# A change to a kernel

A Trainium2 kernel in raw Bass. Each change is traced through the code before it is run; then its result is given, and at the end why.

## The kernel

This version passes the check below. Parts that the changes do not touch are left out, as marked.

~~~python
import math
from contextlib import ExitStack
import concourse.bass as bass
from concourse import mybir
F32 = mybir.dt.float32
BF16 = mybir.dt.bfloat16
F16 = mybir.dt.float16
I16 = mybir.dt.int16
I32 = mybir.dt.int32
ALU = mybir.AluOpType
ACT = mybir.ActivationFunctionType
X_AXIS = mybir.AxisListType.X
P = 128
N_NODES = 12500
N_EDGES = 200000
D = 64
H = 4
HID = 128
LAT = 32
TILES = -(-N_NODES // P)
TAIL = N_NODES - (TILES - 1) * P
NPAD = TILES * P
C = 4
GE = P * C
SLOTS = 8
ROUNDS = -(-N_EDGES // (GE * SLOTS))
GROUPS = ROUNDS * SLOTS
FULL_GROUPS = N_EDGES // GE
EDGE_TAIL_P = (N_EDGES - FULL_GROUPS * GE) // C
TB = 7
BLOCKS = TILES // TB
HALF = TB * P // 2
NEG_SLOPE = 0.2
# ... lines 34 to 40 stand in the diff
STEPS = KT // TB
CHUNK = 8
CHUNKS = KT * P // CHUNK
PER_TILE = P // CHUNK
WIDE_ROW = TILES * CHUNK
COLS = GROUPS * C
# ... lines 47 to 52 stand in the diff
UNIT = (TILES + 1) * LAT
assert STEPS * TB == KT and 2 * STEPS == BLOCKS and sum(PIECES) == TILES and WIDE_ROW % 2 == 0
assert PAIRS * 2 * TB == TILES and SLOTS % 4 == 0 and SLOTS & (SLOTS - 1) == 0 and (N_EDGES - FULL_GROUPS * GE) % C == 0
class Chain:
    def __init__(self, eng, sem):
        self.eng, self.sem, self.base, self.it, self.per, self.n = eng, sem, 0, 0, 0, 0
# ... lines 59 to 61 left out
        self.it, self.per, self.n = it, per, 0
# ... lines 63 to 67 left out
        self.base, self.it, self.per, self.n = per, it, per, 0
# ... lines 69 to 71 left out
        self.it, self.per, self.n = 0, 0, 0
def build(nc, x, edge_attr, src_r, dst_r, dst_b, src_c, dst_c, w, out):
    ctx = ExitStack()
    with ctx:
        def sb(name, shape, dt=F32):
            return ctx.enter_context(nc.sbuf_tensor(name, shape, dt))
        def sem(name):
            return ctx.enter_context(nc.semaphore(name))
# ... lines 80 to 86 stand in the diff
            dict(name="sage4", parts=3, n=D, row=3 * D),
        ]
        slots_free = {parts: sem(f"slots_free_{parts}") for parts in (1, 3)}
        gathered = {parts: [sem(f"gathered_{parts}_{s}") for s in range(SLOTS)] for parts in (1, 3)}
        for ps in passes:
            dt = F32 if ps["parts"] == 1 else BF16
            ps["table"] = nc.dram_tensor(f"table_{ps['name']}", (NPAD, ps["row"]), dt, kind="Internal").ap()
            ps["table_tiles"] = ps["table"].rearrange("(t p) w -> p t w", p=P)
            ps["slots_free"], ps["gathered"] = slots_free[ps["parts"]], gathered[ps["parts"]]
            if ps["parts"] == 1:
                for key in ("first_hot", "first_agg", "first_acc", "rest_hot", "rest_agg", "rest_acc"):
                    ps[key] = sem(f"{key}_{ps['name']}")
# ... lines 99 to 106 stand in the diff
        step_sem = {key: sem(key) for key in step_users}
        def block_count(key, name, b):
            return b + (step_users[key].index(name) * BLOCKS + 1)
        tables_before, xp_before, stored = [], [], PAIRS
# ... lines 111 to 117 stand in the diff
        pair_hot, pair_agg, pair_acc = sem("pair_hot"), sem("pair_agg"), sem("pair_acc")
        piece_loaded = [sem(f"piece_loaded_{j}") for j in range(len(PIECES))]
# ... lines 120 to 128 left out
        rows_free, rows_cut, messages_ready = sem("rows_free"), sem("rows_cut"), sem("messages_ready")
        hot_in, hot_distance = sem("hot_in"), sem("hot_distance")
# ... lines 131 to 137 stand in the diff
        prep_t, span_in, span_red = sem("prep_t"), sem("span_in"), sem("span_red")
# ... lines 139 to 147 left out
        product_read = sem("product_read")
# ... lines 149 to 164 stand in the diff
        NODE = sb("NODE", [P, TILES])
# ... lines 166 to 168 left out
        IDENT = sb("IDENT", [P, P])
        ZEROS = sb("ZEROS", [P, GATW], BF16)
        ZERO = ZEROS[:, 0:P]
# ... lines 172 to 174 left out
        dstb = arena(2 * GE, dt=I32).rearrange("p (a e) -> p a e", a=2)
        gat_slots = arena(SLOTS * C * GAT_ROW)
# ... lines 177 to 179 left out
        onehot_h = [onehots[:, q, :].bitcast(BF16)[:, 0:C * P].rearrange("p (c v) -> p c v", c=C) for q in range(2)]
# ... lines 181 to 191 stand in the diff
        RING = arena(6272, dt=BF16, at=RING_AT).rearrange("p (b v) -> p b v", b=TILES)
        SRC16 = arena((COLS + ROUND_COLS) // 2, dt=I16, at=INDEX_AT)
        taken[0] = 0
        STAGE = arena(TILES * P, dt=BF16)
        MARKS = arena(8 * 512, dt=BF16)
        IOTA16 = arena(WIDE_ROW // 2, dt=F16)
# ... lines 198 to 216 left out
        TARGETS = sb("TARGETS", [P, STEPS + 1])
        INFO = sb("INFO", [P, 2], I32)
        GAINS = sb("GAINS", [P, STEPS], I32)
        rangev = sb("rangev", [P, 2 * H])
        WIDE = sb("WIDE", [P, 1], I32)
        big = sb("big", [P, TB * H * D])
# ... lines 223 to 230 stand in the diff
            slots = slots if ps["parts"] == 1 else slots.bitcast(BF16)
            ps["buf"] = slots.rearrange("p (s c w) -> p s c w", s=SLOTS, c=C)
            if k + 1 < len(passes) and passes[k + 1]["parts"] == 3:
                ps["rows"] = table_rows[:, 0:TB * passes[k + 1]["row"]].rearrange("p (t w) -> p t w", t=TB)
# ... lines 235 to 244 left out
        used = [0]
# ... lines 246 to 252 stand in the diff
        max_mask, max_ones, max_new = early(P, GE), early(P, P), early(P, H)
# ... lines 254 to 266 left out
        MST = sb("MST", [P, 2, D])
        CV = sb("CV", [P, D])
        Web = sb("Web", [P, D])
        epsb = sb("epsb", [P, 1])
# ... lines 271 to 290 left out
        ps_gat = ps_exp_all[:, 64:64 + TB * D]
        ps_exp = ps_exp_all[:, 0:C * 2 * H].rearrange("p (c k) -> p c k", c=C)
        def units(lo, cols):
            return ARENA[:, lo * UNIT:lo * UNIT + (TILES + 1) * cols].rearrange("p (t k) -> p t k", k=cols)
# ... lines 295 to 300 stand in the diff
            (att[:, 1, :], w["L0_gnn_att_dst"].rearrange("h d -> (h d)").partition_broadcast(D)),
# ... lines 302 to 323 left out
        def upper_halves(ap):
            dims = ["a", "b", "c", "d"][:len(ap.shape) - 1]
            lead = " ".join(dims[:-1] + [""]) if len(dims) > 1 else ""
            last = dims[-1]
# ... lines 328 to 331 left out
        def wide(eng):
            return eng.value_load(WIDE[0:1, 0:1], min_val=0, max_val=1)
        def settle(eng):
            eng.sem_inc(waits_passed, 1)
# ... lines 336 to 373 left out
        def cold_rounds(eng, turns, r0, cold_round):
            gain, share, base, first, upto = turns
# ... lines 376 to 379 left out
            first, upto = eng.snap(first, min_val=0, max_val=ROUNDS), eng.snap(upto, min_val=0, max_val=ROUNDS)
# ... lines 381 to 403 left out
        def _(sp):
            for dst, src in const_loads:
                sp.dma_start(dst, src).then_inc(loaded, 16)
            def feed(k):
                ps = passes[k]
                order = full_order[k]
                def load_dst(s, g):
                    sp.wait_ge(dstb_free, g + 1)
                    sp.dma_start(dstb[:, s % 2, :], dst_b[bass.ds(g, 1), :].rearrange("a e -> (a e)").partition_broadcast(P)).then_inc(dstb_loaded[s % 2], 16)
# ... lines 413 to 446 stand in the diff
                sp.dma_start(src_raw, src_c).then_inc(raw_loaded, 16)
# ... lines 448 to 451 left out
                sp.dma_start(RANGES[0:1, :], ranges.rearrange("p k -> (p k)").unsqueeze(0)).then_inc(ranges_loaded, 16)
# ... lines 453 to 470 left out
            def feed_dense(k):
                ps = passes[k]
                row, before = ps["row"], tables_before[k - 1]
                half = len(PIECES) // 2
                if ps["name"] == "dev":
                    sp.wait_ge(build_over, 1)
                    for q in range(2):
# ... lines 478 to 480 left out
                        sp.dma_start(XP_flat[:, :], ps["nodes"][:, q * SRC_HALF * row:(q + 1) * SRC_HALF * row]).then_inc(xp_loaded, 16)
# ... lines 482 to 487 left out
                per = 2 if passes[k - 1]["name"] in STORING else 1
                def load_nodes(e, c):
# ... lines 490 to 502 stand in the diff
            with sp.Fori(0, PAIRS) as b:
# ... lines 504 to 522 left out
        def _(pool):
# ... lines 524 to 532 left out
            pool.iota(big[:, 0:GROUPS], [[1, GROUPS]], base=0, channel_multiplier=0, allow_small_or_imprecise_dtypes=True).then_inc(group_numbers, 1)
# ... lines 534 to 550 left out
            def gather_all(k):
                ps, order = passes[k], full_order[k]
                pool.wait_ge(table_done, 16 * tables_before[k])
                with pool.Fori(0, ROUNDS) as i:
                    for s in range(SLOTS):
                        pool.wait_ge(ps["slots_free"], i * SLOTS + (order * GROUPS + s + 1))
                        pool.wait_ge(idx_loaded[s], i * 16 + (order * ROUNDS * 16 + 16))
                        settle(pool)
                        gather(ps, s)
            def gather_cold(k):
                ps = passes[k]
                pool.wait_ge(table_done, 16 * tables_before[k])
                with pool.Fori(0, pool.value_load(INFO[0:1, 1:2], min_val=1, max_val=ROUNDS)) as i:
                    for s in range(SLOTS):
                        pool.reg_add(taken_slots, taken_slots, 1)
                        pool.wait_ge(ps["slots_free"], pool.snap(taken_slots, min_val=1, max_val=8 * GROUPS))
# ... lines 567 to 590 left out
        def node_tensor(pe, k, b):
# ... lines 592 to 596 left out
            if ps["name"] == "gat":
                for j in range(2 * TB):
                    last = pe.transpose(ps_turn[:, j * P:(j + 1) * P], big[:, j * P:(j + 1) * P], IDENT[:, :])
# ... lines 600 to 602 left out
            for j in range(TB):
                last = pe.transpose(ps_turn[0:kdim, j * P:(j + 1) * P], big[:, j * kdim:(j + 1) * kdim], IDENT[:, :])
# ... lines 605 to 609 left out
            for q in range(2):
                last = pe.matmul(ps_hid[:, 512 * q:512 * q + HALF], wa[:, :], bigT[0:kdim, q * HALF:(q + 1) * HALF], start=True, stop=True)
            last.then_inc(step_sem["hidden"], 1)
            pe.wait_ge(step_sem["relued"], block_count("relued", ps["name"], b))
            for j in range(TB):
                last = pe.matmul(ps_out[:, j * m:(j + 1) * m], hid[:, j * P:(j + 1) * P], wb[:, :], start=True, stop=True)
            last.then_inc(step_sem["product"], 1)
        def gat_product(pe, b):
            pe.wait_ge(step_sem["copied"], block_count("copied", "gat", b))
# ... lines 619 to 621 left out
            for j in range(TB):
                for q in range(2):
                    last = pe.matmul(ps_gat[:, j * D:(j + 1) * D], bigT[:, (2 * j + q) * P:(2 * j + q + 1) * P], MST[:, q, :],
                                     start=(q == 0), stop=(q == 1))
            last.then_inc(step_sem["product"], 1)
        @block.tensor
        def _(pe):
# ... lines 629 to 644 left out
            for k in range(2):
                last = pe.matmul(ps_agg[:, 0:D], biasb[:, k, :], Wl[:, k, :], start=(k == 0), stop=(k == 1))
            last.then_inc(prep_t, 1)
# ... lines 648 to 650 left out
            with pe.Fori(0, PAIRS) as b:
                pe.wait_ge(score_in, b + 1)
                settle(pe)
                for q in range(2):
                    for j in range(TB):
                        last = pe.transpose(ps_turn[0:D, q * 1024 + j * P:q * 1024 + (j + 1) * P],
                                            big[:, (q * TB + j) * D:(q * TB + j + 1) * D], IDENT[:, :])
                    last.then_inc(score_t, 1)
                for q in range(2):
                    pe.wait_ge(score_c, b * 2 + (q + 1))
                    for j in range(q * TB, (q + 1) * TB):
                        last = pe.matmul(ps_out[:, j * 2 * H:(j + 1) * 2 * H], bigT[0:D, j * P:(j + 1) * P], Wa[:, :], start=True, stop=True)
                last.then_inc(score_mm, 1)
# ... lines 664 to 666 left out
            def pass_tensor(k):
                ps = passes[k]
                gat = ps["name"] == "gat"
                n, parts, buf = ps["n"], ps["parts"], ps["buf"]
                hots = [onehot[0], onehot[1], onehot_rest] if parts == 1 else [onehot_h[0], onehot_h[1], onehot_rest_h]
                def aggregate(hot, s, done):
                    sums = ps_sums[hot]
                    if gat:
# ... lines 675 to 681 stand in the diff
                        for q in range(parts):
                            if gat:
                                lhs, rhs = hots[hot][:, c, :], msg[:, s % 2, c, :]
                            elif parts == 1:
# ... lines 686 to 692 stand in the diff
                    count = pe.snap(rest, min_val=1, max_val=GROUPS * TILES)
# ... lines 694 to 705 left out
                def expand(g, lo, hi):
# ... lines 707 to 709 left out
                    with pe.Fori(lo, hi) as t:
# ... lines 711 to 713 left out
                        for c in range(C):
                            for q in range(3):
                                last = pe.matmul(ps_exp[:, c, :], nodehot[:, c * P:(c + 1) * P],
                                                 VALS[:, bass.ds(t, 1), q, :].rearrange("p a k -> p (a k)"),
                                                 start=False, stop=False)
                        last.then_inc(expand_done, 1)
                    pe.matmul(ps_exp_all[:, 0:C * 2 * H], ZERO[:, :], ZERO[:, 0:C * 2 * H],
                              start=False, stop=True).then_inc(expand_open, 1)
                def one_round(i):
                    for s in range(SLOTS):
                        g = i * SLOTS + s
                        load_spans(pe, spans, s, g)
                        last = (s - 1) % SLOTS, *last_span(pe, spans, s)
# ... lines 727 to 729 left out
                        further_tiles(*last)
                        if gat:
                            fill(6)
                            pe.wait_ge(messages_ready, g * 2 + 2)
                            settle(pe)
                            pe.wait_ge(ps["first_hot"], g + 2)
# ... lines 736 to 744 stand in the diff
                            pe.wait_ge(ps["first_acc"], g + 1)
# ... lines 746 to 749 left out
                pe.wait_ge(pass_open, full_order[k] + 1)
# ... lines 751 to 756 left out
                def dense(b, late=None):
# ... lines 758 to 760 left out
                    if gat:
                        pe.wait_ge(step_sem["copied"], block_count("copied", "gat", b))
# ... lines 763 to 768 left out
            def build_tensor():
# ... lines 770 to 774 left out
                def count(c, marks, opens, closes):
                    for q in range(2):
                        at = (c % 2) * 1024 + q * 512
                        last = pe.matmul(ps_turn[:, at:at + WIDE_ROW // 2], marks[:, 0:P], marks[:, P + q * (WIDE_ROW // 2):P + (q + 1) * (WIDE_ROW // 2)],
                                         start=opens, stop=closes)
                    return last
                with pe.Fori(0, CHUNKS // 4) as i:
                    pe.reg_load(bounds, RANGES[0:1, bass.ds(i * 8, 8)])
                    for c in range(4):
                        pairs = pe.snap(bounds[2 * c + 1], min_val=0, max_val=COLS // 2)
                        at = (c % 2) * 2048
# ... lines 786 to 801 left out
                        count(c, MARKS[:, at + 1024:at + 2048], False, True).then_inc(chunk_done, 1)
# ... lines 803 to 805 left out
            def dense_unit(k, t, u, srcs):
                ps = passes[k]
                n = 3 * ps["n"]
                XP = XP_flat[:, 0:srcs * n].rearrange("p (b w) -> p b w", b=srcs)
                for half in range(2):
# ... lines 811 to 813 left out
                    for j in pieces:
                        pe.wait_ge(piece_loaded[j], u * 16 + (16 * pieces_before(k, j) + 16))
                        settle(pe)
                        for b in range(PIECE_AT[j], PIECE_AT[j] + PIECES[j]):
                            last = pe.matmul(ps_dense[half][:, 0:n], RING[:, b, :], XP[:, b, :],
                                             start=(b == PIECE_AT[pieces[0]]), stop=(j == pieces[-1] and b == PIECE_AT[j] + PIECES[j] - 1))
                        last.then_inc(piece_used[j], 1)
            def pass_dense(k):
                ps = passes[k]
                n, buf, row = ps["n"], ps["buf"], ps["row"]
                dev = ps["name"] == "dev"
                def cold_round(r):
                    pe.reg_add(arrived, arrived, 16 * C)
                    for s in range(SLOTS):
                        lo, hi = load_four(pe, spans, s, r * SLOTS + s)
# ... lines 829 to 874 left out
            with pe.If(wide(pe) > 0):
                with pe.Fori(0, GROUPS) as g:
                    pe.wait_ge(max_diag, g + 1)
                    for h in range(H):
                        last = pe.matmul(ps_turn[:, h * GE:(h + 1) * GE], max_ones, max_diags[:, h, :, :].rearrange("p c v -> p (c v)"),
# ... lines 880 to 892 left out
        def _(act):
# ... lines 894 to 900 left out
            act.activation(WSELF[:, :, :], WSELF[:, :, :], ACT.Exp).then_inc(self_exp, 1)
# ... lines 902 to 914 left out
            def node_scalar(k, b, blk):
# ... lines 916 to 932 left out
                act.wait_ge(rows_ready[k + 1], b + 1)
                if name == "sage4":
                    act.dma_start(out[bass.ds(blk * (TB * P), TB * P), :].rearrange("(t p) d -> p t d", p=P),
                                  X[:, bass.ds(blk * TB, TB), :]).then_inc(out_done, 16)
# ... lines 937 to 939 left out
                if name in STORING:
                    source, cols = ps["rows"], nxt["row"] // 3
                    act.wait_ge(table_done, b * 32 + tables_before[k] * 16)
                    settle(act)
                    for q in range(3):
                        act.activation(source[:, :, q * cols:(q + 1) * cols],
                                       upper_halves(parts_of(TB * cols)[q]).rearrange("p (t k) -> p t k", t=TB), ACT.Copy).then_inc(rows_cut, 1)
                    act.wait_ge(rows_cut, b * 3 + (STORING.index(name) * BLOCKS * 3 + 3))
                    act.sem_inc(rows_free, 1)
                    act.dma_start(nxt["nodes"][:, bass.ds(blk * (TB * nxt["row"]), TB * nxt["row"])], source.rearrange("p t w -> p (t w)")).then_inc(table_done, 16)
                act.dma_start(nxt["table_tiles"][:, bass.ds(blk * TB, TB), :], source).then_inc(table_done, 16)
            def build_scalar():
                stage = act.alloc_register("act_stage")
                act.reg_mov(stage, 0)
                with act.Fori(0, KT) as t:
# ... lines 955 to 957 left out
                    for c in range(PER_TILE):
                        act.wait_ge(chunk_done, t * PER_TILE + (c + 3))
                        settle(act)
                        sums = ps_turn[:, (c % 2) * 1024:(c % 2) * 1024 + 1024].rearrange("p (q k) -> p q k", q=2)[:, :, 0:WIDE_ROW // 2]
                        act.activation(to[:, :, c * CHUNK:(c + 1) * CHUNK].rearrange("p (q b) v -> p q b v", q=2),
                                       sums.rearrange("p q (b v) -> p q b v", v=CHUNK), ACT.Copy).then_inc(chunk_read, 1)
                    act.reg_alu(stage, stage, TILES * P, ALU.bitwise_xor)
            def gat_copy(b, late):
# ... lines 966 to 971 stand in the diff
                    build_scalar()
                elif passes[k]["parts"] == 1:
                    with act.Fori(0, BLOCKS) as b:
                        node_scalar(k, b, b)
                elif passes[k]["name"] == "dev":
                    with act.Fori(0, STEPS) as b:
# ... lines 978 to 984 left out
            act.wait_ge(out_done, 16 * BLOCKS)
        def same(dst, src):
            return nc.vector.tensor_scalar(dst, src, 1.0, None, ALU.mult)
        def node_vector(ve, step, k, split, b, blk):
            ps = passes[k]
            name, acc = ps["name"], acc_of[k]
            def blocked(ap):
                return ap[:, bass.ds(blk * TB, TB), :]
            def view(buf, cols):
                return buf.rearrange("p (t k) -> p t k", t=TB) if cols is None else buf[:, 0:TB * cols].rearrange("p (t k) -> p t k", t=TB)
            def bcast(ap, cols):
                return ap.unsqueeze(2).broadcast_to([P, TB, cols])
            def row(ap, cols=D):
# ... lines 998 to 1012 left out
            def store_parts(cols):
                v = parts_of(TB * cols)
                for q in range(2):
                    step(ve.tensor_tensor(v[q + 1], v[q], upper_halves(v[q]), ALU.subtract))
                ve.sem_inc(rows_ready[k + 1], 1)
            if name in STORING:
                if name != "gat":
                    ve.wait_ge(rows_free, b + (STORING.index(name) * BLOCKS + 2))
            y = view(tmp[:, 0, :], D)
            a = blocked(acc)
# ... lines 1023 to 1030 stand in the diff
                if not isinstance(b, int):
                    ve.wait_ge(step_sem["turned"], block_count("turned", "gat", b) + 1)
                    settle(ve)
                step(same(both[:, :, 0:D], xb))
                step(ve.tensor_tensor(both[:, :, D:2 * D], xb, xb, ALU.mult))
                store_parts(2 * D)
            if name == "dev":
# ... lines 1038 to 1049 left out
                ve.sem_inc(dev_in, 1)
                ve.wait_ge(dev_out, b + 1)
# ... lines 1052 to 1065 stand in the diff
                step(ve.tensor_tensor(y, y, row(b2[:, :]), ALU.add))
                layer_norm(b, y, xb)
                step(same(view(big, D), xb))
                store_parts(D)
            if name == "sage1":
                stack = view(big, 2 * D)
# ... lines 1072 to 1087 left out
            if name == "sage3":
                stack = view(big, 2 * LAT)
# ... lines 1090 to 1097 left out
            if name == "sage4":
# ... lines 1099 to 1102 left out
                ve.sem_inc(rows_ready[k + 1], 1)
        def gat_normalise(ve, step, b):
# ... lines 1105 to 1107 left out
            step(same(deg, a[:, :, GATW - 1]))
            step(ve.tensor_scalar(small[:, 5, 0:TB], deg, 1.0, None, ALU.max))
            step(ve.reciprocal(small[:, 5, 0:TB], small[:, 5, 0:TB]))
            step(same(rdeg, small[:, 5, 0:TB]))
# ... lines 1112 to 1118 stand in the diff
        @block.vector
        def _(ve):
# ... lines 1121 to 1229 left out
            with ve.If(wide(ve) > 0):
# ... lines 1231 to 1233 left out
                same(TOP, a_src).then_inc(max_step[3], 1)
                ve.wait_ge(max_step[3], 2)
                ve.sem_inc(max_free, 1)
                with ve.Fori(0, GROUPS) as g:
                    load_span(ve, spans[0], g)
                    lo, hi = span(ve, spans[0])
                    ve.wait_ge(max_gathered, g * (16 * C) + 16 * C)
                    settle(ve)
                    ve.tensor_tensor(max_diags, IDENT[:, :].unsqueeze(1).unsqueeze(1).broadcast_to([P, H, C, P]),
                                     slot.unsqueeze(3).broadcast_to([P, H, C, P]), ALU.mult).then_inc(max_diag, 1)
                    ve.wait_ge(max_spread, g + 1)
                    settle(ve)
                    with ve.Fori(lo, hi) as t:
# ... lines 1247 to 1250 left out
                        ve.tensor_tensor(max_vals, ps_turn[:, :].rearrange("p (h e) -> p h e", h=H),
                                         max_mask.unsqueeze(1).broadcast_to([P, H, GE]), ALU.add).then_inc(max_step[1], 1)
# ... lines 1253 to 1255 left out
                        ve.tensor_tensor(TOP[:, bass.ds(t, 1), :], TOP[:, bass.ds(t, 1), :], max_new.unsqueeze(1), ALU.max).then_inc(max_step[3], 1)
# ... lines 1257 to 1278 left out
            ve.sem_inc(slots_free[1], SLOTS - 1)
# ... lines 1280 to 1286 stand in the diff
                gat = name == "gat"
                acc = acc_of[k]
                oh = [*onehot, onehot_rest] if ps["parts"] == 1 else [*onehot_h, onehot_rest_h]
                def hot(q, cols, t):
                    return ve.scalar_tensor_tensor(oh[q], DST[:, bass.ds(cols, C)].unsqueeze(2).broadcast_to([P, C, P]),
# ... lines 1292 to 1296 left out
                def rest_begin(g, lo, hi):
                    with ve.If(lo + 1 < hi):
                        hot(2, g * C, nc.s_assert_within(lo + 1, 1, TILES - 1, skip_runtime_bounds_check_because="lo + 1 < hi")).then_inc(ps["rest_hot"], 1)
                def sum_last(s, g, lo, hi, frees=True):
# ... lines 1301 to 1303 left out
                    add(lo, (s - 1) % 2).then_inc(ps["first_acc"], 1)
                    with ve.If(lo + 1 < hi):
                        with ve.Fori(lo + 1, hi) as t:
# ... lines 1307 to 1312 left out
                            with ve.If(t + 1 < hi):
                                hot(2, g * C, nc.s_assert_within(t + 1, 1, TILES - 1, skip_runtime_bounds_check_because="t + 1 < hi")).then_inc(ps["rest_hot"], 1)
                    if frees:
                        ve.sem_inc(ps["slots_free"], 1)
# ... lines 1317 to 1323 left out
                def one_round(i):
                    for s in range(SLOTS):
                        g = i * SLOTS + s
                        load_spans(ve, spans, s, g)
                        lo, _ = this_span(ve, spans, s)
                        if not gat:
                            hot(s % 2, g * C + C, lo).then_inc(ps["first_hot"], 1)
# ... lines 1331 to 1337 left out
                        ve.tensor_tensor(lg[:, 0, :, :], ps_exp[:, :, 0:H], buf[:, s, :, D:D + H], ALU.add).then_inc(score_sum, 1)
                        ve.tensor_scalar(dst_in[:, s % 2, :], DST[:, bass.ds(g * C + C, C)], TBASE[:, bass.ds(lo, 1)], None, ALU.subtract).then_inc(hot_in, 1)
# ... lines 1340 to 1343 left out
                        rest_begin(g, *last_span(ve, spans, s))
# ... lines 1345 to 1351 stand in the diff
                        settle(ve)
# ... lines 1353 to 1357 left out
                def finish():
                    rest_begin(GROUPS, *span(ve, spans[3]))
                    sum_last(0, GROUPS, *span(ve, spans[3]), frees=False)
# ... lines 1361 to 1370 stand in the diff
                for reg, value in ((rest, 0), (spans[3][0], 0), (spans[3][1], 1)):
                    ve.reg_mov(reg, value)
                if gat:
                    ve.reg_mov(spread, 1)
                    ve.wait_ge(score_rows_free, PAIRS + 1)
# ... lines 1376 to 1383 stand in the diff
                if gat:
                    load_span(ve, spans[0], 0)
                    spread_dst(0, 0, *span(ve, spans[0]))
                per = node_steps[name]
# ... lines 1388 to 1400 left out
            def build_vector():
# ... lines 1402 to 1459 left out
                def mark_tiles(first, upto):
                    with ve.Fori(first * PER_TILE // 4, upto * PER_TILE // 4) as i:
                        ve.reg_load(bounds, RANGES[0:1, bass.ds(i * 8, 8)])
                        for c in range(4):
                            lo, pairs = ve.snap(bounds[2 * c], min_val=0, max_val=COLS - 1), ve.snap(bounds[2 * c + 1], min_val=0, max_val=COLS // 2)
                            at = (c % 2) * 2048
# ... lines 1466 to 1514 left out
            def pass_dense(k):
                ps = passes[k]
# ... lines 1517 to 1522 stand in the diff
                    ve.tensor_copy(idx[:, s, :], SRC16[:, bass.ds(g * C, C)]).then_inc(ps["slots_free"], 1)
                def hot(cols, t):
                    ring = onehot_ring[:, bass.ds(ve.snap(turn, min_val=0, max_val=1024), GE)].rearrange("p (c v) -> p c v", c=C)
                    return ve.scalar_tensor_tensor(ring, DST[:, bass.ds(cols, C)].unsqueeze(2).broadcast_to([P, C, P]),
                                                   TBASE[:, bass.ds(t, 1)], COL[:, :].unsqueeze(1).broadcast_to([P, C, P]),
# ... lines 1528 to 1531 left out
                def cold_round(r):
                    for s in range(SLOTS):
                        g = r * SLOTS + s
                        lo, hi = load_four(ve, spans, s, g)
# ... lines 1536 to 1558 left out
                def take_dense(t, u, half):
# ... lines 1560 to 1567 left out
                    ve.scalar_tensor_tensor(a, DSUM[:, half, 0:n].unsqueeze(1), FLAG[:, 0:1], a, ALU.mult, ALU.add).then_inc(dense_added, 1)
# ... lines 1569 to 1642 left out
~~~

## The check

Each version is built for the chip and then run in the instruction-level simulator with its race detector on. The run must end, and the outputs must be finite and agree with the reference within bounds. A version can fail by a data race, a semaphore race, a deadlock, NaN or inf, wrong values, a read of memory that it has not written, or a refusal by the build. The simulator fills memory that was never written with NaN and refuses most reads of bytes that still belong to an earlier tile.

## Change 1, to the kernel above

~~~diff
--- before.py
+++ after.py
@@ -34,7 +34,8 @@
 SCORE_RANGE = 16.0
 FAR = -3e38
 LN_EPS = 1e-5
-GATW = H * D + H + 1
+MSGW = H * D + D
+GATW = MSGW + H + 1
 GAT_ROW = D + H
 PAIRS = BLOCKS // 2
 KT = 49
@@ -47,6 +48,7 @@
 ROUND_COLS = SLOTS * C
 TURN_SHARE = (1 << 16) // TB + 1
 AHEAD = 5
+ARENA_COLS = 34114
 PIECES = [14, 14, 14, 7] * 2
 PIECE_AT = [sum(PIECES[:j]) for j in range(len(PIECES))]
 SRC_HALF = TILES // 2
@@ -80,7 +82,7 @@
         passes = [
             dict(name="gat", parts=1, n=GATW, row=GAT_ROW),
             dict(name="dev", parts=3, n=2 * D, row=6 * D),
-            dict(name="gine", parts=1, n=2 * D, row=D),
+            dict(name="gine", parts=3, n=D, row=3 * D),
             dict(name="sage1", parts=3, n=D, row=3 * D),
             dict(name="sage2", parts=3, n=LAT, row=3 * LAT),
             dict(name="sage3", parts=3, n=LAT, row=3 * LAT),
@@ -99,8 +101,9 @@
             else:
                 ps["nodes"] = nc.dram_tensor(f"nodes_{ps['name']}", (P, TILES * ps["row"]), BF16, kind="Internal").ap()
         counts = nc.dram_tensor("counts", (KT, P, TILES * P), BF16, kind="Internal").ap()
+        edge_sums = nc.dram_tensor("edge_sums", (P, TILES * D), F32, kind="Internal").ap()
         ranges = nc.dram_tensor("ranges", (P, TB * 2), I32, kind="Internal").ap()
-        STORING = ["gat", "gine", "sage1", "sage2", "sage3"]
+        STORING = ["gat", "dev", "gine", "sage1", "sage2", "sage3"]
         mlp, norm = ["gine", "sage1", "sage3"], ["gat", "dev", "gine", "sage4"]
         step_users = {"stack_ready": ["gat"] + mlp, "turned": ["gat"] + mlp, "copied": ["gat"] + mlp, "hidden": mlp,
                       "relued": mlp, "product": ["gat"] + mlp, "var_ready": norm, "std_ready": norm}
@@ -111,7 +114,7 @@
         for k, ps in enumerate(passes):
             tables_before.append(stored)
             stored += BLOCKS * (2 if ps["name"] in STORING else 1)
-        xp_loads = [0, 2, 0, BLOCKS, BLOCKS, BLOCKS, BLOCKS]
+        xp_loads = [0, 2, BLOCKS, BLOCKS, BLOCKS, BLOCKS, BLOCKS]
         full_order = {k: i for i, k in enumerate(k for k, ps in enumerate(passes) if ps["parts"] == 1)}
         xp_before = [sum(xp_loads[:k]) for k in range(len(passes))]
         table_done = sem("table_done")
@@ -131,7 +134,8 @@
         score_sum, score_leaky, weight_rest = sem("score_sum"), sem("score_leaky"), sem("weight_rest")
         dstb_free = sem("dstb_free")
         dstb_loaded = [sem(f"dstb_loaded_{s}") for s in range(2)]
-        edges_loaded = [sem(f"edges_loaded_{s}") for s in range(SLOTS)]
+        edges_loaded = [sem(f"edges_loaded_{s}") for s in range(2)]
+        edges_stored, edge_sums_open, edge_sums_loaded, x_again = sem("edges_stored"), sem("edge_sums_open"), sem("edge_sums_loaded"), sem("x_again")
         nodehot_ready, expand_done, expand_open = sem("nodehot_ready"), sem("expand_done"), sem("expand_open")
         logit_ready, weight_ready = sem("logit_ready"), sem("weight_ready")
         dst_loaded, loaded, consts_ready, x_loaded = sem("dst_loaded"), sem("loaded"), sem("consts_ready"), sem("x_loaded")
@@ -149,16 +153,18 @@
         dev_in, dev_out = sem("dev_in"), sem("dev_out")
         pass_open = sem("pass_open")
         rows_ready = [None] + [sem(f"rows_ready_{k}") for k in range(1, len(passes) + 1)]
-        X = sb("X", [P, TILES, D])
-        ARENA = sb("ARENA", [P, 33602])
+        BIG = sb("ARENA", [P, TILES * D + ARENA_COLS])
+        X = BIG[:, 0:TILES * D].rearrange("p (t d) -> p t d", d=D)
+        ARENA = BIG[:, TILES * D:]
         taken = [0]
         def arena(cols, shape=None, dt=F32, at=None):
             if at is None:
                 at, taken[0] = taken[0], taken[0] + cols
-            assert at + cols <= 33602
+            assert at + cols <= ARENA_COLS
             ap = ARENA[:, at:at + cols]
             return ap if dt is F32 else ap.bitcast(dt)
-        ACC = arena(TILES * GATW)
+        ACC = BIG[:, 0:TILES * GATW]
+        taken[0] = TILES * (GATW - D)
         DEG = sb("DEG", [P, TILES])
         RDEG = sb("RDEG", [P, TILES])
         DST = sb("DST", [P, (GROUPS + 1) * C])
@@ -181,11 +187,13 @@
         ONE = sb("ONE", [P, 1])
         dst_in = sb("dst_in", [P, 2, C])
         nodehot = arena(GE // 2, dt=BF16)
-        msg = arena(2 * C * H * D).rearrange("p (a c k) -> p a c k", a=2, c=C)
+        msg = arena(2 * C * MSGW).rearrange("p (a c k) -> p a c k", a=2, c=C)
         wparts = arena(2 * C * 3 * (H + 1)).rearrange("p (a c q h) -> p a c q h", a=2, c=C, q=3)
         lg = arena(3 * C * H).rearrange("p (a c h) -> p a c h", a=3, c=C)
         VALS = arena(TILES * 3 * H, dt=BF16).rearrange("p (t q k) -> p t q k", t=TILES, q=3)
-        ASRC = arena(TILES * 2 * H).rearrange("p (t k) -> p t k", t=TILES)
+        ASRC_flat = arena(TILES * 2 * H)
+        ASRC = ASRC_flat.rearrange("p (t k) -> p t k", t=TILES)
+        X_AGAIN = ASRC_flat[:, 0:TB * D].rearrange("p (t d) -> p t d", d=D)
         WSELF = arena(TILES * H).rearrange("p (t h) -> p t h", t=TILES)
         XP_AT, RING_AT, SLOTS_AT, INDEX_AT = 4 * UNIT, 4 * UNIT + 9408, 4 * UNIT + 9408 + 6272, 4 * UNIT + 9408 + 6272 + 4096
         XP_flat = arena(9408, dt=BF16, at=XP_AT)
@@ -223,8 +231,7 @@
         dst_i = big[:, 0:GROUPS * C].bitcast(I32)
         bigT = sb("bigT", [P, TB * H * D])
         for k, ps in enumerate(passes):
-            wide = {"gine": 2 * D}.get(ps["name"], ps["row"])
-            n_buf = SLOTS * C * wide // (1 if ps["parts"] == 1 else 2)
+            n_buf = SLOTS * C * ps["row"] // (1 if ps["parts"] == 1 else 2)
             at = RING_AT + 3136 if ps["name"] == "dev" else SLOTS_AT
             slots = gat_slots if k == 0 else arena(n_buf, at=at)
             assert k == 0 or at + n_buf <= INDEX_AT
@@ -246,7 +253,7 @@
         def early(rows, cols):
             at = used[0]
             used[0] += cols
-            return ACC[0:rows, at:at + cols]
+            return ARENA[0:rows, at:at + cols]
         TOP = early(P, TILES * H).rearrange("p (t h) -> p t h", t=TILES)
         max_diags = early(P, H * GE).rearrange("p (h c v) -> p h c v", h=H, c=C)
         max_vals = early(P, H * GE).rearrange("p (h e) -> p h e", h=H)
@@ -295,6 +302,7 @@
         acc_of = [ACC[:, :].rearrange("p (t k) -> p t k", k=GATW)] + [
             units({"dev": 0, "gine": 0, "sage1": 0, "sage2": 3, "sage3": 1, "sage4": 0}[ps["name"]], ps["n"]) for ps in passes[1:]]
         Q2, Z, Q4 = units(2, LAT), units(0, LAT), units(2, D)
+        EDGE_SUMS = ARENA[:, 2 * UNIT:2 * UNIT + TILES * D]
         const_loads = [
             (W[:, :], w["L0_gnn_W"]),
             (att[:, 0, :], w["L0_gnn_att_src"].rearrange("h d -> (h d)").partition_broadcast(D)),
@@ -413,34 +421,28 @@
                 def load_idx(s, g):
                     sp.wait_ge(ps["slots_free"], g + (order * GROUPS + 1))
                     sp.dma_start(idx[:, s % SLOTS, :], src_r[:, bass.ds(g * C, C)]).then_inc(idx_loaded[s % SLOTS], 16)
-                def one(i, s, edges):
-                    g = i * SLOTS + s
-                    load_idx(s, g)
-                    if ps["name"] == "gine":
-                        if not edges:
-                            sp.sem_inc(edges_loaded[s], 16)
-                        else:
-                            sp.dma_start(ps["buf"][0:edges, s, :, D:2 * D],
-                                         edge_attr[bass.ds(g * GE, edges * C), :].rearrange("(p c) d -> p c d", c=C)).then_inc(edges_loaded[s], 16)
-                if ps["name"] == "gat":
-                    load_dst(0, 0)
-                    for s in range(AHEAD):
-                        load_idx(s, s)
-                    with sp.Fori(0, ROUNDS - 1) as i:
-                        for s in range(SLOTS):
-                            load_idx(s + AHEAD, i * SLOTS + (s + AHEAD))
-                            load_dst(s + 1, i * SLOTS + (s + 1))
+                def load_edges(s, g, rows):
+                    sp.wait_ge(ps["slots_free"], g + (SLOTS - 1))
+                    if not rows:
+                        sp.sem_inc(edges_loaded[s % 2], 16)
+                        return
+                    sp.dma_start(msg[0:rows, s % 2, :, H * D:MSGW],
+                                 edge_attr[bass.ds(g * GE, rows * C), :].rearrange("(p c) d -> p c d", c=C)).then_inc(edges_loaded[s % 2], 16)
+                load_dst(0, 0)
+                for s in range(AHEAD):
+                    load_idx(s, s)
+                sp.wait_ge(pass_open, 1)
+                with sp.Fori(0, ROUNDS - 1) as i:
                     for s in range(SLOTS):
-                        if s + AHEAD < SLOTS:
-                            load_idx(s + AHEAD, (ROUNDS - 1) * SLOTS + s + AHEAD)
-                        load_dst(s + 1, (ROUNDS - 1) * SLOTS + s + 1)
-                else:
-                    with sp.Fori(0, ROUNDS - 1) as i:
-                        for s in range(SLOTS):
-                            one(i, s, P)
-                    for s in range(SLOTS):
-                        g = (ROUNDS - 1) * SLOTS + s
-                        one(ROUNDS - 1, s, P if g < FULL_GROUPS else EDGE_TAIL_P if g == FULL_GROUPS else 0)
+                        load_idx(s + AHEAD, i * SLOTS + (s + AHEAD))
+                        load_dst(s + 1, i * SLOTS + (s + 1))
+                        load_edges(s, i * SLOTS + s, P)
+                for s in range(SLOTS):
+                    g = (ROUNDS - 1) * SLOTS + s
+                    if s + AHEAD < SLOTS:
+                        load_idx(s + AHEAD, g + AHEAD)
+                    load_dst(s + 1, g + 1)
+                    load_edges(s, g, P if g < FULL_GROUPS else EDGE_TAIL_P if g == FULL_GROUPS else 0)
             def build_sync(sp):
                 sp.wait_ge(arena_open, 1)
                 sp.dma_start(dst_raw, dst_c).then_inc(raw_loaded, 16)
@@ -490,13 +492,19 @@
                     sp.wait_ge(table_done, e * (16 * per) + 16 * (before + per))
                     settle(sp)
                     sp.dma_start(XP_flat[:, bass.ds(c * (TB * row), TB * row)], ps["nodes"][:, bass.ds(c * (TB * row), TB * row)]).then_inc(xp_loaded, 16)
-                if passes[k - 1]["parts"] == 1:
-                    with sp.Fori(0, BLOCKS) as b:
-                        load_nodes(b, b)
+                if passes[k - 1]["name"] == "dev":
+                    with sp.Fori(0, STEPS) as b:
+                        load_nodes(b, b + STEPS)
+                    with sp.Fori(0, STEPS) as b:
+                        load_nodes(b + STEPS, b)
                 else:
                     with sp.Fori(0, STEPS) as b:
                         load_nodes(b * 2, b)
                         load_nodes(b * 2 + 1, b + STEPS)
+                if ps["name"] == "gine":
+                    sp.wait_ge(edge_sums_open, 1)
+                    sp.wait_ge(edges_stored, 16 * BLOCKS)
+                    sp.dma_start(EDGE_SUMS, edge_sums).then_inc(edge_sums_loaded, 16)
                 with sp.Fori(1, KT) as t:
                     for j in range(len(PIECES)):
                         load_piece(j, t, pieces_before(k, j))(PIECE_AT[j])
@@ -675,7 +683,7 @@
                         upper = upper_halves([*(onehots[:, q, :] for q in range(2)), onehot_rest_flat][hot])
                         for c in range(C):
                             for q in range(3):
-                                pe.matmul(sums[:, H * D:H * D + (H if q else H + 1)], upper[:, c * P:(c + 1) * P],
+                                pe.matmul(sums[:, MSGW:MSGW + (H if q else H + 1)], upper[:, c * P:(c + 1) * P],
                                           upper_halves(wparts[:, s % 2, c, q, 0:H if q else H + 1]),
                                           start=(c == 0 and q == 0), stop=(c == C - 1 and q == 2))
                     for c in range(C):
@@ -686,7 +694,7 @@
                                 lhs, rhs = hots[hot][:, c, :], buf[:, s, c, 0:n]
                             else:
                                 lhs, rhs = hots[hot][:, c, :], buf[:, s, c, q * n:(q + 1) * n]
-                            last = pe.matmul(sums[:, 0:H * D if gat else n], lhs, rhs, start=(c == 0 and q == 0), stop=(c == C - 1 and q == parts - 1))
+                            last = pe.matmul(sums[:, 0:MSGW if gat else n], lhs, rhs, start=(c == 0 and q == 0), stop=(c == C - 1 and q == parts - 1))
                     last.then_inc(done, 1)
                 def further_tile(prev):
                     pe.reg_add(rest, rest, 1)
@@ -736,9 +744,8 @@
                         else:
                             pe.wait_ge(ps["gathered"][s], i * (16 * C) + (full_order[k] * ROUNDS + 1) * 16 * C)
                         settle(pe)
-                        if ps["name"] == "gine":
-                            pe.wait_ge(edges_loaded[s], i * 16 + 16)
-                            settle(pe)
+                        pe.wait_ge(edges_loaded[s % 2], i * (SLOTS // 2 * 16) + (16 * (s // 2) + 16))
+                        settle(pe)
                         if not gat:
                             pe.wait_ge(ps["first_hot"], g + 1)
                             settle(pe)
@@ -966,6 +973,9 @@
                 late()
                 act.wait_ge(step_sem["turned"], block_count("turned", "gat", b))
                 act.activation(bigT[:, :], ps_turn[:, 0:TB * H * D], ACT.Copy).then_inc(step_sem["copied"], 1)
+                act.dma_start(edge_sums[:, bass.ds(b * (TB * D), TB * D)].rearrange("p (t d) -> p t d", d=D),
+                              acc_of[0][:, bass.ds(b * TB, TB), H * D:MSGW]).then_inc(edges_stored, 16)
+                act.dma_start(X_AGAIN, x[bass.ds(b * (TB * P), TB * P), :].rearrange("(t p) d -> p t d", p=P)).then_inc(x_again, 16)
             for k in range(len(passes)):
                 if k == 0:
                     sweep(act, one_round, lambda: None, gat_copy, lambda b: node_scalar(0, b, b))
@@ -1023,8 +1033,10 @@
             xb = blocked(X)
             if name == "gat":
                 ve.wait_ge(step_sem["product"], block_count("product", ps["name"], b))
-                step(ve.tensor_tensor(y, view(ps_gat, D), xb, ALU.add))
+                ve.wait_ge(x_again, b * 16 + 16)
+                step(ve.tensor_tensor(y, view(ps_gat, D), X_AGAIN, ALU.add))
                 ve.sem_inc(product_read, 1)
+                ve.wait_ge(edges_stored, b * 16 + 16)
                 step(ve.tensor_tensor(y, y, row(CV[:, :]), ALU.add))
                 layer_norm(b, y, xb)
                 both = view(big, 2 * D)
@@ -1052,14 +1064,16 @@
                 step(ve.tensor_tensor(v, v, y, ALU.mult))
                 step(ve.tensor_tensor(y, v, xb, ALU.add))
                 layer_norm(b, y, xb)
-                ve.sem_inc(rows_ready[k + 1], 1)
+                step(same(view(big, D), xb))
+                store_parts(D)
             if name == "gine":
                 stack = view(big, 2 * D)
                 u = view(tmp[:, 2, :], D)
                 step(ve.tensor_tensor(u, row(Web[:, :]), bcast(DEG[:, bass.ds(blk * TB, TB)], D), ALU.mult))
                 step(ve.tensor_tensor(u, u, a[:, :, 0:D], ALU.add))
                 step(ve.scalar_tensor_tensor(stack[:, :, 0:D], xb, epsb[:, :], u, ALU.mult, ALU.add))
-                step(same(stack[:, :, D:2 * D], a[:, :, D:2 * D]))
+                ve.wait_ge(edge_sums_loaded, 16)
+                step(same(stack[:, :, D:2 * D], blocked(EDGE_SUMS.rearrange("p (t d) -> p t d", d=D))))
                 ve.sem_inc(step_sem["stack_ready"], 1)
                 ve.wait_ge(step_sem["product"], block_count("product", ps["name"], b))
                 step(ve.tensor_tensor(y, view(ps_out, D), xb, ALU.add))
@@ -1112,7 +1126,7 @@
             sums = a[:, :, 0:H * D].rearrange("p t (h d) -> p t h d", h=H)
             b4 = big[:, :].rearrange("p (t h d) -> p t h d", t=TB, h=H)
             dd = small[:, 6, 0:TB * H].rearrange("p (t h) -> p t h", t=TB)
-            step(ve.tensor_scalar(dd, a[:, :, H * D:H * D + H], 1e-16, None, ALU.add))
+            step(ve.tensor_scalar(dd, a[:, :, MSGW:MSGW + H], 1e-16, None, ALU.add))
             step(ve.reciprocal(dd, dd))
             step(ve.tensor_tensor(b4, sums, dd.unsqueeze(3).broadcast_to([P, TB, H, D]), ALU.mult))
             ve.sem_inc(step_sem["stack_ready"], 1)
@@ -1280,7 +1294,7 @@
             ve.sem_inc(rows_free, 2)
             ve.sem_inc(product_read, 1)
             ve.sem_inc(dstb_free, 2)
-            node_steps = {"gat": 7, "dev": 19, "gine": 17, "sage1": 6, "sage2": 5, "sage3": 6, "sage4": 11}
+            node_steps = {"gat": 7, "dev": 22, "gine": 17, "sage1": 6, "sage2": 5, "sage3": 6, "sage4": 11}
             def pass_vector(k):
                 ps = passes[k]
                 name, n, buf = ps["name"], ps["n"], ps["buf"]
@@ -1345,7 +1359,7 @@
                         spread_dst(i, s + 1, *next_span(ve, spans, s))
                         ve.wait_ge(weight_ready, g + 1)
                         ve.tensor_tensor(weights[1], weights[0], upper_halves(weights[0]), ALU.subtract).then_inc(weight_rest, 1)
-                        ve.tensor_tensor(msg[:, s % 2, :, :].rearrange("p c (h d) -> p c h d", h=H),
+                        ve.tensor_tensor(msg[:, s % 2, :, 0:H * D].rearrange("p c (h d) -> p c h d", h=H),
                                          buf[:, s, :, 0:D].unsqueeze(2).broadcast_to([P, C, H, D]),
                                          weights[0].unsqueeze(3).broadcast_to([P, C, H, D]), ALU.mult).then_inc(messages_ready, 1)
                         ve.wait_ge(ps["first_acc"], g + 1)
@@ -1361,10 +1375,15 @@
                     ve.wait_ge(ps["first_acc"], GROUPS + 2)
                     settle(ve)
                 if gat:
-                    step(ve.tensor_tensor(acc[:, :, 0:H * D].rearrange("p t (h d) -> p t h d", h=H),
-                                          X[:, :, :].unsqueeze(2).broadcast_to([P, TILES, H, D]),
-                                          WSELF[:, :, :].unsqueeze(3).broadcast_to([P, TILES, H, D]), ALU.mult))
-                    step(ve.tensor_copy(acc[:, :, H * D:H * D + H], WSELF[:, :, :]))
+                    first = big[:, 0:D].unsqueeze(1)
+                    step(same(first, X[:, 0:1, :]))
+                    for lo, hi, own in ((20, TILES, X[:, 20:TILES, :]), (4, 20, X[:, 4:20, :]), (1, 4, X[:, 1:4, :]), (0, 1, first)):
+                        assert lo * GATW >= min(hi, 20) * D or lo == 0
+                        step(ve.tensor_tensor(acc[:, lo:hi, 0:H * D].rearrange("p t (h d) -> p t h d", h=H),
+                                              own.unsqueeze(2).broadcast_to([P, hi - lo, H, D]),
+                                              WSELF[:, lo:hi, :].unsqueeze(3).broadcast_to([P, hi - lo, H, D]), ALU.mult))
+                    step(ve.memset(acc[:, :, H * D:MSGW], 0.0))
+                    step(ve.tensor_copy(acc[:, :, MSGW:MSGW + H], WSELF[:, :, :]))
                     step(ve.memset(acc[:, :, GATW - 1:GATW], 0.0))
                 else:
                     step(ve.memset(acc, 0.0))
@@ -1376,8 +1395,6 @@
                     settle(ve)
                     ve.sem_inc(logit_ready, 1)
                     ve.sem_inc(ps["first_hot"], 1)
-                if name == "gine":
-                    step(ve.tensor_scalar(epsb[:, :], epsb[:, :], 1.0, None, ALU.add))
                 ve.sem_inc(ps["first_acc"], 1)
                 ve.sem_inc(ps["rest_acc"], 1)
                 ve.sem_inc(pass_open, 1)
@@ -1517,6 +1534,9 @@
                 name, n, acc = ps["name"], ps["n"], acc_of[k]
                 per = node_steps[name]
                 step(ve.memset(acc, 0.0))
+                if name == "gine":
+                    step(ve.tensor_scalar(epsb[:, :], epsb[:, :], 1.0, None, ALU.add))
+                    ve.sem_inc(edge_sums_open, 1)
                 r0 = ve.value_load(INFO[0:1, 0:1], min_val=0, max_val=ROUNDS - 1)
                 begin_turns(ve, turns)
                 def take_indices(s, g):
~~~

### Trace

1. Hunks in order.
- GATW goes from 261 to 256+64+4+1 = 325 and MSGW is 320. ARENA_COLS is 34114 (it was 33602).
- gine becomes parts=3, n=64, row=192.
- There is a new DRAM tensor `edge_sums`, and STORING gains "dev".
- `xp_loads` for gine becomes BLOCKS = 14.
- `edges_loaded` shrinks to two semaphores. New ones are `edges_stored`, `edge_sums_open`, `edge_sums_loaded` and `x_again`.
- X and ARENA become views of BIG, and ACC is BIG[:, 0:31850], so it overlaps X.
- `msg` is widened, and X_AGAIN overlays ASRC.
- Slot sizes use `row`; `early` moves to ARENA; EDGE_SUMS sits at ARENA 2*UNIT.
- sync: `load_edges` into msg; gine node loads in dev's order; one EDGE_SUMS load.
- tensor: column ranges use MSGW, and the edge wait becomes unconditional.
- scalar: two DMAs in `gat_copy`.
- vector: X_AGAIN operand, dev stores parts, gine reads EDGE_SUMS, ACC initialised in four pieces, the epsb step moved, dev's steps 19→22.

2. Space. BIG has 6272 + 34114 = 40386 columns, 161544 B. The former X and ARENA were 25088 + 134408 = 159496 B. Growth is 2048 B, plus 128 B for `ZEROS = sb("ZEROS", [P, GATW], BF16)`. The full SBUF total cannot be formed, since many `sb` lines are left out. Inside the arena, `taken[0] = TILES * (GATW - D)` is 98*261 = 25578, the old start. `msg` grows from 2*4*256 = 2048 to 2*4*320 = 2560, which is exactly the added 512. ACC ends at BIG 31850 = ARENA 25578, so the next arena piece abuts it.

3. Does the initialisation of ACC destroy X before X is read? Row t of ACC is at columns 325t. Piece 20..98 writes from 6500, beyond X's end of 6272. Piece 4..20 writes 1300 to 6500 and reads X 256 to 1280; tiles 0..3 (0 to 256) survive. Piece 1..4 writes from 325 and reads 64 to 256. Tile 0 comes from `first`, copied into big beforehand. The assert is weak for lo=20 (it compares with 1280), but 6500 ≥ 6272 holds anyway. `memset` of H*D:MSGW touches columns 256..319 of each row only after all four pieces. Each is a `step` on one engine. No X value is lost.

4. Might another engine still be reading X or big then? PE's score transposes read `big`; WSELF depends on their results through score_mm, so they are finished. The table-row stores of the score loop are in unprinted lines; whether any takes X directly cannot be seen. `ve.wait_ge(score_rows_free, PAIRS + 1)` names staged rows, and it stands after the initialisation. This remains a residual risk.

5. `load_edges`: the wait is `slots_free >= g + 7`. The initial value is SLOTS-1 = 7, and vector iteration m adds one after summing group m-1. After group j is summed the value is j+9. Group 0 passes at 7, group 1 at 8 and group 2 at 9, which means group 0 is summed and PE has finished with msg[0]. A middle trip, g=100, needs 107, so group 98 is summed. The half is free.

6. Can two DMAs fill the same edge semaphore? Group g+2 starts only after group g was aggregated and summed, and PE waits for g's edges before aggregating. PE's target is `i*64 + 16*(s//2) + 16`; for s=0,2,4,6 it is 16,32,48,64. Each target belongs to one DMA. The warning that a shared semaphore can be filled by a later transfer therefore does not apply.

7. Tail: 200000 = 390*512 + 320, so FULL_GROUPS = 390 and EDGE_TAIL_P = 80. GROUPS = 392. Group 390 writes 80 rows; group 391 only does `sem_inc(..., 16)`. Older finite rows stay in the halves, written by 388 and 389. There is no unwritten read.

8. Deadlock on sync? Order: idx(g+5), dst(g+1), edges(g). Edges(g) needs the sum of g-2, made in vector iteration g-1. That iteration spreads group g, whose dst was issued before edges(g-1), itself waiting only on the sum of g-3. PE's aggregate of g-2 needs edges(g-2), which are earlier still. `sp.wait_ge(pass_open, 1)` follows idx 0..4 and dst 0, while vector raises pass_open before `spread_dst(0, 0, ...)`. No cycle appears.

9. PSUM: 325 fp32 is 1300 B, inside one 2 KiB bank. The five-column group finishes before the 320-column group's start=True clears the bits; as the Trainium skill's PSUM page says, only bits are cleared, never data, so the finished columns stay.

10. Gat node stage: block b writes X columns 448b..448b+447; ACC block b is 2275b..2275b+2274. Since 448(b+1) ≤ 2275(b+1), only blocks up to b are overwritten. Their sums and DEG were read by vector, and the edge columns are covered by `ve.wait_ge(edges_stored, b * 16 + 16)` before `layer_norm(b, y, xb)`. At b=0 this overwrites tiles 0 and 1 after their store landed. Block 13 writes 5824..6271, in ACC blocks 2 already stored.

11. X_AGAIN has one buffer. Can the DMA of block b+1 overwrite it while vector reads block b, or mix into x_again or edges_stored? Vector normalises b+1 before finishing node b, as `block_count("turned", "gat", b) + 1` shows, so `turned` alone does not order this. `gat_copy` begins with `late()`. The lines that pass `late` in `sweep` are left out; the scalar call hands sweep `lambda b: node_scalar(0, b, b)`. If `late` is node_scalar of block b, it waits for var_ready and rows_ready, both after vector's X_AGAIN read and edges_stored wait. Then only one block's DMAs are outstanding, and the next comes after. That reading fits the names but is not proven by a printed line.

12. X_AGAIN takes 448 of ASRC's 784 columns, first written by `gat_copy`, inside the sweep. Its source is `x[ds(b*896, 896)]`, reaching row 12544 at b=13. `out` is addressed over the same rows, so padded node tensors are the likely form; x's own shape is not printed.

13. dev as a storing pass: `ps["rows"]` now exists because gine has parts 3, 7*192 columns. table_done advances 32 per block; tables_before and sync's per=2 use the same list. rows_cut and rows_free use STORING.index, now 1, in pass order. Added steps: one `same` and two in `store_parts`, 19+3 = 22. The old rows_ready increment is replaced by the one inside store_parts. The sync order b+STEPS, then b, has to match the scalar branch, whose lines are left out.

14. gine: acc units 0..1 (0..6335), EDGE_SUMS 6336..12607, XP from 12672. dev's acc (0..12671) overlaps EDGE_SUMS, but `edge_sums_open` is raised after dev's vector work and the memset. Sync also waits for `edges_stored >= 224`, all 14 blocks. Vector waits `edge_sums_loaded >= 16`. XP needs 98*192 bf16 = 9408 words, exact; the slot buffer is 3072 ≤ 4096. epsb is still raised once, before any gine node step. node_steps 17 is unchanged, because the copy is replaced by a copy.

15. Weighing. No printed line yields a fault. The riskiest new access is X_AGAIN reused block after block; `late()` ahead of the DMA is what appears to close it, and the ACC/X overlap is closed by the edges_stored wait. If it fails, a data race at X_AGAIN or at X during initialisation is the first candidate. The forecast is a pass.

Verdict before the run: it passes the check (chance of passing: 68 in 100).

### Result

The version passed the check.

## Why change 1 passed

A near version failed with a semaphore race:

~~~text
SemaphoreRace: SP (I-367) increments semaphore 194:edges_loaded_1 from 3120 to 3136 and is not ordered after PE (I-3524)'s wait for it >= 3120, which can be met by SP (I-360) (incremented it to 3120) and also by this update: on hardware the wait may pass after either.
~~~

From that version to this one:

~~~diff
--- before.py
+++ after.py
@@ -423,8 +423,8 @@
                     sp.dma_start(idx[:, s % SLOTS, :], src_r[:, bass.ds(g * C, C)]).then_inc(idx_loaded[s % SLOTS], 16)
                 def load_edges(s, g, rows):
+                    sp.wait_ge(ps["slots_free"], g + (SLOTS - 1))
                     if not rows:
                         sp.sem_inc(edges_loaded[s % 2], 16)
                         return
-                    sp.wait_ge(ps["slots_free"], g + (SLOTS - 1))
                     sp.dma_start(msg[0:rows, s % 2, :, H * D:MSGW],
                                  edge_attr[bass.ds(g * GE, rows * C), :].rearrange("(p c) d -> p c d", c=C)).then_inc(edges_loaded[s % 2], 16)
~~~

The easiest break was the last odd group. GROUPS is 392, FULL_GROUPS is 390, so `load_edges` gets rows 128 up to group 389, 80 for 390 and 0 for 391, where it only does `sp.sem_inc(edges_loaded[s % 2], 16)`. Odd groups share `edges_loaded_1`: 389 is the 195th, target 3120; 391 is the 196th, 3136. PE's wait for 389 (i=48, s=5) is 48*64 + 48 = 3120.

`sp.wait_ge(ps["slots_free"], g + (SLOTS - 1))` now stands before `if not rows:`. For 391 it needs 398, and vector gives j+9 after summing group j, so 389 has been aggregated and PE's wait has passed.

In the near version the wait stood after the `return`. The last `slots_free` wait ahead of the increment for 391 was then group 390's, 397, which shows group 388 summed, not 389. Hence the message: SP (I-367) moves 3120 to 3136 unordered after PE (I-3524)'s wait for 3120. It names both sides.

The deciding rule is the one behind the message: an increment that a wait did not count, and by which the wait can also be met, must be ordered after that wait or after the increments that the wait counted, and here it was ordered after neither. The Trainium skill's DMA page gives the same hazard for transfers sharing a semaphore: later increments can fill an earlier count. There PE could read 389's edge rows before they land (not run).

On a chip. No chip run of this version is shown, and a pass in the simulator leaves that open.

The trace in hindsight. The forecast was right. Steps 5 and 6 decided it: the `slots_free` wait, counted as j+9, keeps increment g+2 behind PE's use of group g. A slip, in step 6: "Each target belongs to one DMA"; the target 3136 on `edges_loaded_1` is met by group 391's `sem_inc`, as step 7 itself says, and the trace did not single out that the wait precedes the early return.

Steps 4, 11, 12 and 13 rested partly on left-out lines: score-loop readers of X, where `late` comes from, x's shape, and the scalar block order. The pass settles these for the simulator only.

To carry over. When transfers share a semaphore by parity, check that the wait holding back the next increment also covers the branch that only increments, especially the empty last group.
